# A change to a kernel

A Trainium2 kernel in Tile for eight cores. Each change is traced through the code before it is run; then its result is given, and at the end why.

## The inputs

From the reference program:

~~~python
kernel_name = 'mk_flamingo_gated_d1_seqx_r4_b3d528'
~~~

The reference program's inputs, by name, type and shape, before any split over the cores:

~~~text
x: bfloat16 [4, 512, 256]
ctx_1024: bfloat16 [4, 512, 256]
g_xattn: bfloat16 [1]
g_ffn: bfloat16 [1]
L0_xattn_W_kv: bfloat16 [256, 512]
L0_xattn_W_q: bfloat16 [256, 256]
L0_xattn_W_proj: bfloat16 [256, 256]
L0_xattn_b_proj: bfloat16 [256]
L0_ffn_gate_w: bfloat16 [8, 256]
L0_ffn_w_up: bfloat16 [8, 768, 256]
L0_ffn_w_down: bfloat16 [8, 256, 384]
L0_ffn_sg_gate: bfloat16 [384, 256]
L0_ffn_sg_up: bfloat16 [384, 256]
L0_ffn_sg_down: bfloat16 [256, 384]
~~~

## The kernel

This version passes the check below.

~~~python
import concourse.bass as bass
from concourse import bass_isa, mybir
from concourse.masks import make_identity
BF = mybir.dt.bfloat16
F32 = mybir.dt.float32
ALU = mybir.AluOpType
ACT = mybir.ActivationFunctionType
EPS = 1e-5
SUM_LO = 1e-25
SUM_HI = 1e30
CORES = ("core_a", "core_b", "hbm")
def input_shard_spec():
    return {
        "x": (("core_a", "core_b"), "hbm", None),
        "ctx_1024": (("core_a", "core_b"), None, None),
        "L0_ffn_w_up": (CORES, None, None),
        "L0_ffn_w_down": (CORES, None, None),
    }
def kernel(tc, ins, outs):
    with (
        tc.sbuf_pool(name="const", bufs=1) as cp,
        tc.sbuf_pool(name="work", bufs=2) as wp,
        tc.psum_pool(name="ps_s", bufs=2) as ps_s,
        tc.psum_pool(name="ps_acc", bufs=2) as ps_acc,
        tc.psum_pool(name="ps_w", bufs=2) as ps_w,
        tc.manual_schedule(engines={mybir.EngineType.PE, mybir.EngineType.Activation, mybir.EngineType.DVE, mybir.EngineType.Pool}),
    ):
        body(tc, ins, outs, cp, wp, ps_s, ps_acc, ps_w)
def body(tc, ins, outs, cp, wp, ps_s, ps_acc, ps_w):
    nc = tc.nc
    V, G, A, T, S = nc.vector, nc.gpsimd, nc.scalar, nc.tensor, nc.sync
    out = outs[0]
    n = 128
    def load(eng, shape, src, name):
        t = cp.tile(shape, BF, name=name)
        eng.dma_start(out=t[:], in_=src)
        return t
    x_src = ins["x"][0].rearrange("(t p) d -> p t d", p=128)
    ctx_src = ins["ctx_1024"][0].rearrange("(t p) d -> p t d", p=128)
    kv_src = ins["L0_xattn_W_kv"][:].rearrange("(t p) d -> p t d", p=128)
    x_sb = cp.tile([128, 2, 256], BF, name="x_sb")
    ctx_sb = cp.tile([128, 4, 256], BF, name="ctx_sb")
    wkv = cp.tile([128, 2, 512], BF, name="wkv")
    S.dma_start(out=x_sb[:, 0], in_=x_src[:, 0])
    A.dma_start(out=ctx_sb[:, 0:2], in_=ctx_src[:, 0:2])
    S.dma_start(out=wkv[:, :, 0:256], in_=kv_src[:, :, 0:256])
    A.dma_start(out=ctx_sb[:, 2:4], in_=ctx_src[:, 2:4])
    wq = load(S, [128, 2, 256], ins["L0_xattn_W_q"][:].rearrange("(t p) d -> p t d", p=128), "wq")
    S.dma_start(out=wkv[:, :, 256:512], in_=kv_src[:, :, 256:512])
    S.dma_start(out=x_sb[:, 1], in_=x_src[:, 1])
    up_e = load(S, [128, 6, 256], ins["L0_ffn_w_up"][0].rearrange("(t p) d -> p t d", p=128), "up_e")
    dn_e = load(S, [128, 2, 384], ins["L0_ffn_w_down"][0].rearrange("(t p) f -> p t f", p=128), "dn_e")
    gate_s = load(S, [128, 3, 256], ins["L0_ffn_sg_gate"][:].rearrange("(t p) d -> p t d", p=128), "gate_s")
    up_s = load(S, [128, 3, 256], ins["L0_ffn_sg_up"][:].rearrange("(t p) d -> p t d", p=128), "up_s")
    dn_s = load(S, [128, 2, 384], ins["L0_ffn_sg_down"][:].rearrange("(t p) f -> p t f", p=128), "dn_s")
    wp_sb = load(S, [128, 2, 256], ins["L0_xattn_W_proj"][:].rearrange("(t p) d -> p t d", p=128), "wp_sb")
    bp = cp.tile([128, 256], BF, name="bp")
    G.memset(bp[:], 0.0)
    S.dma_start(out=bp[0:1], in_=ins["L0_xattn_b_proj"][:].unsqueeze(0))
    gw = cp.tile([128, 256], BF, name="gw")
    G.memset(gw[:], 0.0)
    S.dma_start(out=gw[0:8], in_=ins["L0_ffn_gate_w"][:])
    gg = cp.tile([128, 2], BF, name="gg")
    S.dma_start(out=gg[:, 0:1], in_=ins["g_xattn"][:].partition_broadcast(128))
    S.dma_start(out=gg[:, 1:2], in_=ins["g_ffn"][:].partition_broadcast(128))
    ident = cp.tile([128, 128], BF, name="ident")
    make_identity(nc, ident[:])
    nhalf = cp.tile([128, 2], F32, name="nhalf")
    G.memset(nhalf[:], -0.5)
    warm = cp.tile([128, 2], F32, name="warm")
    A.activation(out=warm[:], in_=nhalf[:], func=ACT.Exp)
    mask = cp.tile([128, 8], F32, name="mask")
    G.memset(mask[:], 1.0)
    G.affine_select(out=mask[:], in_=mask[:], compare_op=ALU.is_ge, fill=0.0, base=0, pattern=[[-16, 8]], channel_multiplier=1)
    G.affine_select(out=mask[:], in_=mask[:], compare_op=ALU.is_ge, fill=0.0, base=15, pattern=[[16, 8]], channel_multiplier=-1)
    maskb = cp.tile([128, 8], BF, name="maskb")
    G.tensor_copy(maskb[:], mask[:])
    zer = cp.tile([128, 512], BF, name="zer")
    V.memset(zer[:], 0.0)
    Vp = cp.tile([128, 4, 16, 32], BF, name="Vp")
    sf = cp.tile([128, 4, 512], F32, name="sf")
    pr = cp.tile([128, 4, 512], BF, name="pr")
    mx2 = cp.tile([128, 2, 512], F32, name="mx2")
    oT = cp.tile([128, 128], BF, name="oT")
    onesb = cp.tile([128, 128], BF, name="onesb")
    G.memset(onesb[:], 1.0)
    Va = cp.tile([128, 4, 16, 17], BF, name="Va")
    G.memset(Va[:, :, :, 16:17], 1.0)
    th = cp.tile([128, 2], F32, name="th")
    def rstd_of(mv, k):
        rs = wp.tile([128, 2], F32, name="rs")
        V.tensor_scalar(rs[:, 0:k], mv[:, 0:k, 1], EPS, None, ALU.add)
        G.tensor_tensor(rs[:, 0:k], rs[:, 0:k], nhalf[:, 0:k], ALU.pow)
        return rs
    xn = cp.tile([128, 2, 256], BF, name="xn")
    ln = {}
    def ln1a(t):
        st = wp.tile([128, 1, 6], F32, name="st")
        mv = wp.tile([128, 1, 2], F32, name="mv")
        V.bn_stats(st[:, 0], x_sb[:, t])
        V.bn_aggr(mv[:, 0], st[:, 0])
        ln[t] = mv, rstd_of(mv, 1)
    def ln1b(t):
        mv, rs1 = ln[t]
        V.tensor_scalar(xn[:, t], x_sb[:, t], mv[:, 0, 0:1], rs1[:, 0:1], ALU.subtract, ALU.mult)
    ctxT = cp.tile([128, 2, 512], BF, name="ctxT")
    def ctrans(kh):
        pt = ps_s.tile([128, 2, 2, 128], BF, name="pt", tag="s")
        for k in range(2):
            for c in range(2):
                T.transpose(pt[:, c, k], ctx_sb[:, 2 * kh + k, c * 128 : (c + 1) * 128], ident[:])
        A.copy(ctxT[:, :, kh * 256 : (kh + 1) * 256], pt[:].rearrange("p c k q -> p c (k q)"))
    xnT = cp.tile([128, 2, 256], BF, name="xnT")
    KT = cp.tile([128, 2, 512], BF, name="KT")
    QT = cp.tile([128, 2, 256], BF, name="QT")
    QTm = cp.tile([128, 2, 8, 256], BF, name="QTm")
    def kproj(g, lo, hi, eng):
        pk = ps_w.tile([128, 512], F32, name="pk", tag="w")
        for c in range(2):
            T.matmul(pk[:, lo:hi], lhsT=wkv[:, c, g * 128 : (g + 1) * 128], rhs=ctxT[:, c, lo:hi], start=c == 0, stop=c == 1)
        (A.copy if eng is A else V.tensor_copy)(KT[:, g, lo:hi], pk[:, lo:hi])
    def xtrans(t):
        pt = ps_w.tile([128, 2, 128], BF, name="pt", tag="w")
        for c in range(2):
            T.transpose(pt[:, c], xn[:, t, c * 128 : (c + 1) * 128], ident[:])
        V.tensor_copy(xnT[:, :, t * n : (t + 1) * n], pt[:])
    def qproj(g):
        pq = ps_acc.tile([128, n], F32, name="pq", tag="acc")
        for c in range(2):
            T.matmul(pq[:], lhsT=wq[:, c, g * 128 : (g + 1) * 128], rhs=xnT[:, c, 0:n], start=c == 0, stop=c == 1)
        return pq
    def qproj1():
        pq = ps_w.tile([128, 2, n], F32, name="pq1", tag="w")
        for g in range(2):
            for c in range(2):
                T.matmul(pq[:, g], lhsT=wq[:, c, g * 128 : (g + 1) * 128], rhs=xnT[:, c, n:], start=c == 0, stop=c == 1)
        V.tensor_copy(QT[:, :, n:], pq[:])
    def qmask(g, t, hq, eng, src=None):
        sl = slice(t * n, (t + 1) * n)
        src = QT[:, g, sl] if src is None else src[:]
        hs = slice(4 * hq, 4 * hq + 4)
        eng.tensor_tensor(QTm[:, g, hs, sl], src.unsqueeze(1).to_broadcast([128, 4, n]), maskb[:, hs].unsqueeze(2).to_broadcast([128, 4, n]), ALU.mult)
    def vproj(kk):
        pv = ps_w.tile([128, 2, 256], F32, name="pv", tag="w")
        for j in range(2):
            k = 2 * kk + j
            for c in range(2):
                T.matmul(pv[:, j], lhsT=ctxT[:, c, k * 128 : (k + 1) * 128], rhs=wkv[:, c, 256:512], start=c == 0, stop=c == 1)
        V.tensor_copy(Va[:, 2 * kk : 2 * kk + 2, :, 0:16], pv[:].rearrange("p j (h d) -> p j h d", d=16))
    pes = {}
    Os = [None, None]
    def sunit(ti, u, go=True):
        q, kh = divmod(u, 2)
        g, hq = divmod(q, 2)
        s = ps_s.tile([128, 2, 4, n], F32, name="s", tag="s")
        for j in range(2):
            k = 2 * kh + j
            T.matmul(s[:, j], lhsT=KT[:, g, k * 128 : (k + 1) * 128], rhs=QTm[:, g, 4 * hq : 4 * hq + 4, ti * n : (ti + 1) * n], start=True, stop=True)
        pes[ti, u] = s
        if go:
            eunit(ti, u)
    def eunit(ti, u):
        s = pes[ti, u]
        pe = wp.tile([128, 2, 4, n], BF, name="pe", bufs=8)
        A.activation(out=pe[:], in_=s[:], func=ACT.Exp, scale=0.25)
        pes[ti, u] = pe
    def pvunit(ti, q):
        if q == 0:
            Os[ti] = ps_acc.tile([128, 16, 17], F32, name="O", tag="acc")
        for hh in range(4):
            h = 4 * q + hh
            for k in range(4):
                T.matmul(Os[ti][:, h], lhsT=pes[ti, 2 * q + k // 2][:, k % 2, hh], rhs=Va[:, k, h], start=k == 0, stop=k == 3)
    mine = [cp.tile([128, 768], BF, name=f"mine{k}") for k in range(3)]
    wall = [cp.tile([128, 8, 768], BF, name=f"wall{k}") for k in range(3)]
    wsh = cp.tile([128, 3, 768], BF, name="wsh")
    ofin = [cp.tile([128, 256], BF, name=f"ofin{k}") for k in range(2)]
    oall = [cp.tile([128, 8, 256], BF, name=f"oall{k}") for k in range(2)]
    PIECES = [(0, 0, 128)] + [(1, lo, lo + 32) for lo in (0, 32, 64, 96)]
    gT = cp.tile([128, 2, 8], BF, name="gT")
    def wpiece(dst, gate, up, dn, ft, evac=True):
        pw = ps_w.tile([128, 6, 128], BF, name="pw", tag="w")
        for gu, src in ((0, gate), (1, up)):
            for c in range(2):
                T.transpose(pw[:, 2 * gu + c], src[:, ft, c * 128 : (c + 1) * 128], ident[:])
        for c in range(2):
            T.transpose(pw[:, 4 + c], dn[:, c, ft * 128 : (ft + 1) * 128], ident[:])
        if evac:
            V.tensor_copy(dst, pw[:].rearrange("p a b -> p (a b)"))
        return pw
    with tc.collective(
        replica_groups=[list(range(8))],
        shared_outs=[w[:] for w in wall] + [oall[k][lo:hi] for k, lo, hi in PIECES],
        sems=8,
    ) as cc:
        def own(ft):
            wpiece(mine[ft][:], up_e[:, 0:3], up_e[:, 3:6], dn_e, ft)
            inc = cc.remote_dma_broadcast_einops(wall[ft][:], mine[ft][:], remote_sem=cc.sems[ft], repeat="R p f -> S p R f")
            cc.wait_inc(cc.sems[ft], inc, acquire=[wall[ft][:]])
        def shared(ft, evac=True):
            return wpiece(wsh[:, ft], gate_s, up_s, dn_s, ft, evac)
        def shared_evac(ft, pw):
            V.tensor_copy(wsh[:, ft], pw[:].rearrange("p a b -> p (a b)"))
        def gates():
            pg = ps_w.tile([128, 2, 128], BF, name="pg", tag="w")
            for c in range(2):
                T.transpose(pg[:, c], gw[:, c * 128 : (c + 1) * 128], ident[:])
            V.tensor_copy(gT[:], pg[:, :, 0:8])
        x1s = [cp.tile([128, 256], F32, name=f"x1_{k}") for k in range(2)]
        xTs = [cp.tile([128, 2, n], BF, name=f"xT_{k}") for k in range(2)]
        xcs = [cp.tile([128, 8, 2, n], BF, name=f"xc_{k}") for k in range(2)]
        combs = [cp.tile([128, 8], BF, name=f"comb_{k}") for k in range(2)]
        tmp = {}
        def check(ti):
            sums = Os[ti][:, :, 16]
            cl = wp.tile([128, 16], F32, name="cl")
            V.tensor_scalar(cl[:], sums, SUM_LO, SUM_HI, ALU.max, ALU.min)
            bad = wp.tile([128, 16], BF, name="bad")
            V.tensor_tensor(bad[:], cl[:], sums, ALU.not_equal)
            tmp["bad", ti] = bad
        def flag(ti):
            pn = ps_w.tile([128, 16], F32, name="pn", tag="w")
            T.matmul(pn[:], lhsT=onesb[:], rhs=tmp["bad", ti][:], start=True, stop=True)
            fl = wp.tile([1, 1], mybir.dt.int32, name="fl")
            V.tensor_reduce(fl[:], pn[0:1, :], axis=mybir.AxisListType.X, op=ALU.max)
            tmp["fl", ti] = fl
        def guard(ti):
            reg = nc.values_load(tmp["fl", ti][0:1, 0:1], engines=[mybir.EngineType.PE, mybir.EngineType.Activation, mybir.EngineType.DVE, mybir.EngineType.Pool])
            with tc.If(reg != 0):
                exact(ti, tmp[ti])
        def exact(ti, On):
            V.memset(Vp[:], 0.0)
            V.tensor_copy(Vp[:, :, :, 0:17], Va[:])
            for q in range(4):
                g, hq = divmod(q, 2)
                for k in range(4):
                    ss = ps_w.tile([128, 512], F32, name="ss", tag="w")
                    T.matmul(ss[:], lhsT=KT[:, g, k * 128 : (k + 1) * 128], rhs=QTm[:, g, 4 * hq : 4 * hq + 4, ti * n : (ti + 1) * n], start=True, stop=True)
                    V.tensor_copy(sf[:, k], ss[:])
                V.tensor_tensor(mx2[:], sf[:, 0:2], sf[:, 2:4], ALU.max)
                V.tensor_tensor(mx2[:, 0], mx2[:, 0], mx2[:, 1], ALU.max)
                G.partition_all_reduce(mx2[:, 1], mx2[:, 0], 128, bass_isa.ReduceOp.max)
                V.tensor_tensor(sf[:], sf[:], mx2[:, 1].unsqueeze(1).to_broadcast([128, 4, 512]), ALU.subtract)
                A.activation(out=sf[:], in_=sf[:], func=ACT.Tanh, scale=0.125)
                V.tensor_scalar(sf[:], sf[:], -1.0, 1.0, ALU.mult, ALU.add)
                V.reciprocal(sf[:], sf[:])
                V.tensor_scalar(pr[:], sf[:], 2.0, -1.0, ALU.mult, ALU.add)
                po = ps_w.tile([128, 4, n], F32, name="po", tag="w")
                for k in range(4):
                    T.matmul(po[:], lhsT=Vp[:, k, 4 * q : 4 * q + 4], rhs=pr[:, k], start=k == 0, stop=k == 3)
                for h in range(4):
                    V.tensor_copy(oT[32 * h : 32 * h + 32], po[32 * h : 32 * h + 32, h])
                pt = ps_w.tile([128, 4, 32], BF, name="ptx", tag="w")
                T.transpose(pt[:].rearrange("p h d -> p (h d)"), oT[:], ident[:])
                rx = wp.tile([128, 4, 1], F32, name="rx")
                V.reciprocal(rx[:], pt[:, :, 16:17])
                V.tensor_tensor(On[:, q * 64 : (q + 1) * 64].rearrange("p (h d) -> p h d", d=16), pt[:, :, 0:16], rx[:].to_broadcast([n, 4, 16]), ALU.mult)
        def mid1r(ti):
            rec = wp.tile([128, 16, 1], F32, name="rec")
            V.reciprocal(rec[:], Os[ti][:, :, 16:17])
            tmp[ti] = rec
        def mid1(ti):
            O = Os[ti]
            rec = tmp[ti]
            On = wp.tile([128, 256], BF, name="On")
            V.tensor_tensor(On[:].rearrange("p (h d) -> p h d", d=16), O[:, :, 0:16], rec[:].to_broadcast([n, 16, 16]), ALU.mult)
            tmp[ti] = On
        def copyT(ti, dst, src):
            (V.tensor_copy if ti == 0 else A.copy)(dst, src)
        def mid1b(ti):
            pt = ps_w.tile([128, 2, 128], BF, name="pt2", tag="w")
            for c in range(2):
                T.transpose(pt[:, c], tmp[ti][:, c * 128 : (c + 1) * 128], ident[:])
            OnT = wp.tile([128, 2, n], BF, name="OnT")
            copyT(ti, OnT[:], pt[:])
            tmp[ti] = OnT
        def mid2(ti):
            pp = ps_w.tile([128, 256], F32, name="pp", tag="w")
            T.matmul(pp[:], lhsT=onesb[:], rhs=bp[:], start=True, stop=False)
            for c in range(2):
                T.matmul(pp[:], lhsT=tmp[ti][:, c], rhs=wp_sb[:, c], start=False, stop=c == 1)
            x1 = x1s[ti]
            V.scalar_tensor_tensor(x1[:], pp[:], th[:, 0:1], x_sb[:, ti], ALU.mult, ALU.add)
            st2 = wp.tile([128, 1, 6], F32, name="st2")
            mv2 = wp.tile([128, 1, 2], F32, name="mv2")
            V.bn_stats(st2[:, 0], x1[:])
            V.bn_aggr(mv2[:, 0], st2[:, 0])
            rs2 = rstd_of(mv2, 1)
            tmp[ti] = mv2, rs2
        def mid2b(ti):
            mv2, rs2 = tmp[ti]
            x1 = x1s[ti]
            xn2 = wp.tile([128, 256], BF, name="xn2")
            V.tensor_scalar(xn2[:], x1[:], mv2[:, 0, 0:1], rs2[:, 0:1], ALU.subtract, ALU.mult)
            tmp[ti] = xn2
        def mid3(ti):
            pt = ps_w.tile([128, 2, 128], BF, name="pt3", tag="w")
            for c in range(2):
                T.transpose(pt[:, c], tmp[ti][:, c * 128 : (c + 1) * 128], ident[:])
            V.tensor_copy(xTs[ti][:], pt[:])
        def mid4(ti):
            pl = ps_w.tile([128, 8], F32, name="pl", tag="w")
            for c in range(2):
                T.matmul(pl[:], lhsT=xTs[ti][:, c], rhs=gT[:, c], start=c == 0, stop=c == 1)
            m8 = wp.tile([128, 8], F32, name="m8")
            V.max(m8[:], pl[:])
            nb = wp.tile([128, 1], F32, name="nb")
            V.tensor_scalar(nb[:], m8[:, 0:1], m8[:, 1:2], -0.5, ALU.add, ALU.mult)
            sel = wp.tile([128, 8], F32, name="sel")
            V.tensor_scalar(sel[:], pl[:], m8[:, 1:2], 0.5, ALU.is_ge, ALU.mult)
            sg = wp.tile([128, 8], F32, name="sg")
            A.activation(out=sg[:], in_=pl[:], func=ACT.Tanh, bias=nb[:])
            tmp[ti] = sg, sel
        def mid4b(ti):
            sg, sel = tmp[ti]
            V.scalar_tensor_tensor(combs[ti][:], sg[:], 1.0, sel[:], ALU.add, ALU.mult)
        def mid5(ti, hf, mult=True):
            pc = ps_w.tile([128, 4, n], F32, name="pc", tag="w")
            for q in range(4):
                e = 4 * hf + q
                T.matmul(pc[:, q], lhsT=combs[ti][:, e : e + 1].to_broadcast([n, 128]), rhs=ident[:], start=True, stop=True)
            tmp["pc", ti, hf] = pc
            if not mult:
                return
            for k in range(2):
                mid5k(ti, hf, k)
        def mid5k(ti, hf, k):
            pc = tmp["pc", ti, hf]
            V.tensor_tensor(xcs[ti][:, 4 * hf : 4 * hf + 4, k], pc[:], xTs[ti][:, k].unsqueeze(1).to_broadcast([128, 4, n]), ALU.mult)
        order = [(8, f) for f in range(3)] + [(e, f) for lo in (0, 4) for f in range(3) for e in range(lo, lo + 4)]
        Ys = [None, None]
        hhs = {}
        done = [0, 0]
        def W(e, f):
            return wsh[:, f] if e == 8 else wall[f][:, e]
        def gu_mm(ti, us, big):
            ug = g_mm(ti, us, big)
            u_mm(ti, ug)
            return ug
        def g_mm(ti, us, big=True):
            m = 4 if big else 2
            gu = (ps_s if big else ps_w).tile([128, 2, m, n], F32, name="gu", tag="s" if big else "w")
            for ui, (e, f) in enumerate(us):
                w = W(e, f)
                for k in range(2):
                    T.matmul(gu[:, 0, ui], lhsT=w[:, k * 128 : (k + 1) * 128], rhs=xTs[ti][:, k], start=k == 0, stop=k == 1)
            return us, gu
        def u_mm(ti, ug):
            us, gu = ug
            for ui, (e, f) in enumerate(us):
                w = W(e, f)
                for k in range(2):
                    r = xTs[ti][:, k] if e == 8 else xcs[ti][:, e, k]
                    T.matmul(gu[:, 1, ui], lhsT=w[:, 256 + k * 128 : 256 + (k + 1) * 128], rhs=r, start=k == 0, stop=k == 1)
        def silu(ug):
            us, gu = ug
            nu = len(us)
            h1 = wp.tile([128, 4, n], F32, name="h1", bufs=3)
            A.activation(out=h1[:, :nu], in_=gu[:, 0, :nu], func=ACT.Silu)
            return us, gu, h1
        def mul(ug):
            us, gu, h1 = ug
            nu = len(us)
            hh = wp.tile([128, 4, n], BF, name="hh", bufs=4)
            V.tensor_tensor(hh[:, :nu], h1[:, :nu], gu[:, 1, :nu], ALU.mult)
            return us, hh
        def silu_t(ug):
            us, gu = ug
            nu = len(us)
            tt = wp.tile([128, 4, n], F32, name="tt")
            A.activation(out=tt[:, :nu], in_=gu[:, 0, :nu], func=ACT.Tanh, scale=0.5)
            return us, gu, tt
        def mul_t(ug):
            us, gu, tt = ug
            nu = len(us)
            hh = wp.tile([128, 4, n], BF, name="hh", bufs=4)
            h1 = wp.tile([128, 4, n], F32, name="h1", bufs=3)
            V.scalar_tensor_tensor(h1[:, :nu], tt[:, :nu], 1.0, gu[:, 0, :nu], ALU.add, ALU.mult)
            V.scalar_tensor_tensor(hh[:, :nu], h1[:, :nu], 0.5, gu[:, 1, :nu], ALU.mult, ALU.mult)
            return us, hh
        def y_unit(ti, uh):
            us, hh = uh
            if Ys[ti] is None:
                Ys[ti] = ps_acc.tile([128, 256], F32, name="Y", tag="acc")
            for ui, (e, f) in enumerate(us):
                T.matmul(Ys[ti][:], lhsT=hh[:, ui], rhs=W(e, f)[:, 512:768], start=done[ti] == 0, stop=done[ti] == 26)
                done[ti] += 1
        def fin(ti):
            V.scalar_tensor_tensor(ofin[ti][:], Ys[ti][:], th[:, 1:2], x1s[ti][:], ALU.mult, ALU.add)
            dst = out.rearrange("b (h t) d -> t (b h) d", h=2)
            for j, (k, lo, hi) in enumerate(PIECES):
                if k == ti:
                    inc = cc.remote_dma_broadcast_einops(oall[k][lo:hi], ofin[k][lo:hi], remote_sem=cc.sems[3 + j], repeat="R p f -> S p R f")
                    cc.wait_inc(cc.sems[3 + j], inc, acquire=[oall[k][lo:hi]])
                    S.dma_start(out=dst[k * n + lo : k * n + hi], in_=oall[k][lo:hi])
        def spin(k):
            dm = ps_acc.tile([128, 512], F32, name="dm", tag="acc")
            for _ in range(k):
                T.matmul(dm[:], lhsT=zer[:, 0:128], rhs=zer[:], start=True, stop=True)
        spin(6)
        ln1a(0)
        ln1b(0)
        ctrans(0)
        ctrans(1)
        xtrans(0)
        kproj(0, 0, 256, A)
        pq = qproj(0)
        kproj(0, 256, 512, A)
        qmask(0, 0, 0, V, pq)
        pq1 = qproj(1)
        V.tensor_copy(QT[:, 1, 0:n], pq1[:])
        sunit(0, 0)
        qmask(0, 0, 1, V, pq)
        sunit(0, 1)
        ln1a(1)
        kproj(1, 0, 512, V)
        ln1b(1)
        qmask(1, 0, 0, G)
        qmask(1, 0, 1, G)
        sunit(0, 2)
        vproj(0)
        sunit(0, 3)
        vproj(1)
        xtrans(1)
        sunit(0, 4)
        sunit(0, 5)
        own(0)
        pvunit(0, 0)
        qproj1()
        sunit(0, 6)
        for g in range(2):
            for hq in range(2):
                qmask(g, 1, hq, V if g + hq == 0 else G)
        pvunit(0, 1)
        own(1)
        sunit(0, 7)
        gates()
        own(2)
        sunit(1, 0)
        pvunit(0, 2)
        sunit(1, 1)
        pvunit(0, 3)
        check(0)
        mid1r(0)
        A.activation(out=th[:], in_=gg[:], func=ACT.Tanh)
        sunit(1, 2)
        flag(0)
        mid1(0)
        shared(0)
        guard(0)
        mid1b(0)
        sunit(1, 3)
        mid2(0)
        pvunit(1, 0)
        sunit(1, 4)
        shared(1)
        sunit(1, 5)
        pvunit(1, 1)
        sunit(1, 6)
        mid2b(0)
        mid3(0)
        p2 = shared(2, False)
        mid4(0)
        shared_evac(2, p2)
        sunit(1, 7)
        pvunit(1, 2)
        mid4b(0)
        mid5(0, 0)
        u0 = gu_mm(0, order[0:3], True)
        u0 = silu(u0)
        groups = [order[i : i + 4] for i in range(3, 27, 4)]
        prev = None
        for i, us in enumerate(groups):
            g = g_mm(0, us)
            if i == 0:
                pvunit(1, 3)
            u_mm(0, g)
            g = silu(g)
            if i == 0:
                y0u = mul(u0)
            if i == 1:
                y_unit(0, y0u)
                check(1)
                mid1r(1)
                flag(1)
                mid1(1)
            if i == 2:
                guard(1)
                mid1b(1)
            if i == 5:
                mid3(1)
            cur = mul(g)
            if i == 4:
                mid2b(1)
            if i == 3:
                mid2(1)
            if i == 1:
                mid5(0, 1)
            if i > 0:
                y_unit(0, prev)
            prev = cur
        groups = [order[0:3]] + [order[i : i + 4] for i in range(3, 23, 4)]
        mid4(1)
        a = silu(gu_mm(1, groups[0], True))
        mid4b(1)
        b = g_mm(1, groups[1])
        mid5(1, 0)
        y_unit(0, prev)
        u_mm(1, b)
        b = silu(b)
        a = mul(a)
        fin(0)
        b = mul(b)
        c = g_mm(1, groups[2])
        y_unit(1, a)
        u_mm(1, c)
        c = mul(silu(c))
        mid5(1, 1, False)
        mid5k(1, 1, 0)
        y_unit(1, b)
        d = gu_mm(1, groups[3], True)
        d = mul(silu(d))
        mid5k(1, 1, 1)
        y_unit(1, c)
        prev = d
        for us in groups[4:]:
            cur = mul(silu(gu_mm(1, us, True)))
            y_unit(1, prev)
            prev = cur
        e0 = mul(silu(gu_mm(1, order[23:25], False)))
        e1 = mul(silu(gu_mm(1, order[25:27], False)))
        y_unit(1, prev)
        y_unit(1, e0)
        y_unit(1, e1)
        fin(1)
~~~

## The check

Each version is built for the chip and then run in the instruction-level simulator with its race detector on. The run must end, and the outputs must be finite and agree with the reference within bounds. A version can fail by a data race, a semaphore race, a deadlock, NaN or inf, wrong values, a read of memory that it has not written, or a refusal by the build. The simulator fills memory that was never written with NaN and refuses most reads of bytes that still belong to an earlier tile. Tile gives a tile its slot at its first write; tiles of one tag take their slots in the order in which the code first writes them, while other ready work may be reordered; a deadlock over slots is found when the kernel is built.

## Change 1, to the kernel above

~~~diff
--- before.py
+++ after.py
@@ -324,9 +324,14 @@
                 return
             for k in range(2):
                 mid5k(ti, hf, k)
-        def mid5k(ti, hf, k):
+        def mid5k(ti, hf, ep):
             pc = tmp["pc", ti, hf]
-            V.tensor_tensor(xcs[ti][:, 4 * hf : 4 * hf + 4, k], pc[:], xTs[ti][:, k].unsqueeze(1).to_broadcast([128, 4, n]), ALU.mult)
+            V.tensor_tensor(
+                xcs[ti][:, 4 * hf + 2 * ep : 4 * hf + 2 * ep + 2],
+                pc[:, 2 * ep : 2 * ep + 2].unsqueeze(2).to_broadcast([128, 2, 2, n]),
+                xTs[ti][:].unsqueeze(1).to_broadcast([128, 2, 2, n]),
+                ALU.mult,
+            )
         order = [(8, f) for f in range(3)] + [(e, f) for lo in (0, 4) for f in range(3) for e in range(lo, lo + 4)]
         Ys = [None, None]
         hhs = {}
@@ -446,9 +451,10 @@
         sunit(1, 2)
         flag(0)
         mid1(0)
-        shared(0)
+        p0 = shared(0, False)
         guard(0)
         mid1b(0)
+        shared_evac(0, p0)
         sunit(1, 3)
         mid2(0)
         pvunit(1, 0)
@@ -469,38 +475,42 @@
         u0 = gu_mm(0, order[0:3], True)
         u0 = silu(u0)
         groups = [order[i : i + 4] for i in range(3, 27, 4)]
-        prev = None
-        for i, us in enumerate(groups):
-            g = g_mm(0, us)
-            if i == 0:
-                pvunit(1, 3)
-            u_mm(0, g)
-            g = silu(g)
-            if i == 0:
-                y0u = mul(u0)
-            if i == 1:
-                y_unit(0, y0u)
-                check(1)
-                mid1r(1)
-                flag(1)
-                mid1(1)
-            if i == 2:
-                guard(1)
-                mid1b(1)
-            if i == 5:
-                mid3(1)
-            cur = mul(g)
-            if i == 4:
-                mid2b(1)
-            if i == 3:
-                mid2(1)
-            if i == 1:
-                mid5(0, 1)
-            if i > 0:
-                y_unit(0, prev)
-            prev = cur
+        g = g_mm(0, groups[0])
+        pvunit(1, 3)
+        u_mm(0, g)
+        g = silu(g)
+        u0 = mul(u0)
+        h0 = mul(g)
+        g1 = silu(gu_mm(0, groups[1], True))
+        y_unit(0, u0)
+        check(1)
+        mid1r(1)
+        flag(1)
+        mid1(1)
+        mid5(0, 1, False)
+        y_unit(0, h0)
+        g2 = silu(gu_mm(0, groups[2], True))
+        guard(1)
+        mid1b(1)
+        h1 = mul(g1)
+        mid5k(0, 1, 0)
+        mid5k(0, 1, 1)
+        y_unit(0, h1)
+        g3 = silu(gu_mm(0, groups[3], True))
+        h2 = mul(g2)
+        mid2(1)
+        y_unit(0, h2)
+        h3 = mul(g3)
+        g4 = silu(gu_mm(0, groups[4], True))
+        y_unit(0, h3)
+        h4 = mul(g4)
+        mid2b(1)
+        g5 = silu(gu_mm(0, groups[5], True))
+        mid3(1)
+        y_unit(0, h4)
+        mid4(1)
+        prev = mul(g5)
         groups = [order[0:3]] + [order[i : i + 4] for i in range(3, 23, 4)]
-        mid4(1)
         a = silu(gu_mm(1, groups[0], True))
         mid4b(1)
         b = g_mm(1, groups[1])
@@ -517,10 +527,10 @@
         c = mul(silu(c))
         mid5(1, 1, False)
         mid5k(1, 1, 0)
+        mid5k(1, 1, 1)
         y_unit(1, b)
         d = gu_mm(1, groups[3], True)
         d = mul(silu(d))
-        mid5k(1, 1, 1)
         y_unit(1, c)
         prev = d
         for us in groups[4:]:
~~~

### Trace

1. The diff, hunk by hunk.
 - `mid5k` takes `ep` in place of `k`: one call now covers two experts and both k halves, reading `pc` (PSUM, tag "w") and `xTs`, writing `xcs`.
 - `shared(0)` becomes `p0 = shared(0, False)`, with `shared_evac(0, p0)` after `guard(0)` and `mid1b(0)`. One "w" slot stays held longer.
 - The ti=0 expert loop is unrolled and reordered: tags "s", "w", "acc", "h1", "hh". `mid5(0, 1, False)` holds a "w" slot across `guard(1)` and `mid1b(1)`, and `mid4(1)` moves before `prev = mul(g5)`.
 - `mid5k(1, 1, 1)` moves before `y_unit(1, b)`.

2. Indices of the new `mid5k`. For hf=1, ep=0 the output is `xcs[ti][:, 4:6]`, shape [128,2,2,128]. Input one is `pc[:, 0:2].unsqueeze(2)`, so each expert column repeats over k. Input two is `xTs[ti][:].unsqueeze(1)`, so both k halves repeat over experts. Element (e,k,t) is pc[e,t]·xT[k,t], the old product. ep=0 and ep=1 together write experts 4..7, both k. `mid5` with `mult=True` still loops over 0 and 1, so hf=0 writes 0..3 in full.

3. Legality. The pc operand has free dims with steps (128, 0, 1) and counts (2, 2, 128). The Trainium skill gives this instruction three 3-D patterns, and describes partitions as a separate channel count beside the step/count pairs, so three free dims fit. Only `pc` is in PSUM; the second input is SBUF bf16, and the output is SBUF bf16, so neither the single-PSUM-input rule nor the 4-byte PSUM write rule is touched. The pc slice for ep=1 starts 1024 bytes into its bank, which is aligned.

4. `p0` across `guard(0)`: can slots run out? "w" has two buffers. First writes in order: `pn`, `p0`, then in the If 16 `ss`, 4 `po` and 4 `ptx` tiles, then `pt2`. `pn` is read last by `V.tensor_reduce(fl[:], pn[0:1, :], ...)`, ahead of `p0`, so one slot is available to `exact`. `p0` is released only by a DVE copy after the If.

5. Can `exact` run on one slot? Each `ss` is copied by `V.tensor_copy(sf[:, k], ss[:])` before the next `ss` is written. `po` is written after the fourth `ss` copy and emptied into `oT` by four copies. `ptx` needs `oT`, and its last reader is the `On` multiply; then the next q starts. Never do two of these tiles have to live together. Slots come from a free pool, so the second `ss` can take the slot that the first returned. A strict rotation would hand it `p0`'s slot, whose release stands behind it in DVE order, and that would be a cycle. The described allocation is by free slot, so the question closes that way, with some residual risk.

6. After the If, `pt2` takes the free slot; `copyT(0, ...)` empties it on DVE and `shared_evac(0, p0)` follows. PE's `pt2` transposes do not need `p0` released. `wsh[:, 0]` is written well before its first reader, `gu_mm(0, order[0:3], True)`.

7. `pc` across `guard(1)` is the same shape: `pn`, `pc`, exact's 24 tiles, `pt2`. `pn` is reduced in `flag(1)` before `pc` is written. After the If, `pt2` goes through `A.copy`, which waits on PE only. Then `mid5k(0, 1, 0)` and `mid5k(0, 1, 1)` release `pc` ahead of `mid2`'s `pp`. `combs[0]` was written by `mid4b(0)` earlier.

8. Tag "s" in the unrolled loop. `u0` holds slot A and group 0 slot B. `u0 = mul(u0)` frees A for group 1; `h0 = mul(g)` frees B for group 2. `h1 = mul(g1)` stands before group 3's matmuls, `h2` before group 4's, `h3` before group 5's, `h4` before `a`, and `prev = mul(g5)` before `b`. Every needed release precedes the new first write in program order, so no engine waits on its own later work.

9. SBUF tags. "h1" has 3 buffers: u0, g, g1, then g2 reuses u0's, already read by `mul(u0)`. At most g1 and g2 are live there. "hh" has 4: u0, h0, h1, h2; h3 reuses u0's, and `y_unit(0, u0)` is long before it. At the end a and b are live with h4 and prev already consumed. The Python names `h1`, `h2` in the body do not alter tags, since tiles carry `name=`, and `silu` has its own local.

10. Accumulation in Y0. `done[0]` runs: u0 gives 0..2, h0 3..6, h1 7..10, h2 11..14, h3 15..18, h4 19..22, `y_unit(0, prev)` 23..26. Start falls at 0 and stop at 26 as the code tests. Y0 needs O0's "acc" slot; O0's last reads are `check(0)`, `mid1r(0)` and `mid1(0)`, earlier. Y1 needs O1's, read by `mid1(1)` before.

11. Are experts ready? groups[0..2] are experts 0..3 for f=0,1,2, and need hf=0 only. groups[3..5] are experts 4..7, first read in `g3`, after both `mid5k(0, 1, ·)`. For ti=1, groups[4] is the first with experts 4..7, and both `mid5k(1, 1, ·)` precede it.

12. The `tmp[1]` chain: `mid1r` stores rec, `mid1` On, `guard` passes On to `exact`, `mid1b` stores OnT, `mid2` the pair, `mid2b` xn2, `mid3` reads it, `mid4` stores sg and sel, `mid4b` reads them. The order is intact; `pvunit(1, 3)` still completes O1 before `check(1)`. `mid4(1)`'s `pl` follows `pt3`, and `mid5(1, 0)`'s `pc` comes after `pl`'s DVE and ACT reads.

13. Weighing. Values, shapes and bank use all agree with the old arithmetic, and ordering between engines stays under Tile's dependency tracking. No remote semaphore changes. The riskiest place is a "w" tile held across `exact`; it closes because each inner tile is emptied, by `V.tensor_copy(sf[:, k], ss[:])` and its kin, before the next is written, leaving one slot enough. The forecast is a pass, with a build deadlock over "w" as the main alternative.

Verdict before the run: it passes the check (chance of passing: 73 in 100).

### Result

The version deadlocked.

~~~text
concourse.bass_interp.DeadlockException: Deadlock detected!
Tile ss_470 (needed by I-467, BassTileConditionalBlock from kernel.py::229) is waiting for a slot of tag 'w' of pool 'ps_w' (bufs=2); only 1 of that tag's slots is held (by pw_454), but this control-flow block can't start until as many are free as its body uses.
If the tiles on a line above must be live at the same time, raise bufs= for their tag or give some of them another tag.
Core 0, ins I-607, InstMatmult from kernel.py::273 deadlocked waiting for instruction I-503, InstTensorTensor from kernel.py::257 to complete in instruction I-607
Core 0, ins I-607, InstMatmult from kernel.py::273 deadlocked waiting for instruction I-537, InstTensorTensor from kernel.py::257 to complete in instruction I-607
Core 0, ins I-607, InstMatmult from kernel.py::273 deadlocked waiting for instruction I-602, InstMatmult from kernel.py::254 to start in instruction I-607
Core 0, ins I-607, InstMatmult from kernel.py::273 deadlocked waiting for instruction I-467, BassTileConditionalBlock from kernel.py::229 to start in instruction I-607
Core 0, ins I-608, InstMatmult from kernel.py::273 deadlocked waiting for instruction I-602, InstMatmult from kernel.py::254 to start in instruction I-608
Core 0, ins I-608, InstMatmult from kernel.py::273 deadlocked waiting for instruction I-607, InstMatmult from kernel.py::273 to start in instruction I-608
Core 0, ins I-610, InstTensorCopy from kernel.py::269 deadlocked waiting for instruction I-608, InstMatmult from kernel.py::273 to complete in instruction I-610
Core 0, ins I-610, InstTensorCopy from kernel.py::269 deadlocked waiting for instruction I-607, InstMatm
~~~

## Trying a fix

The first lines of the message say that the conditional block I-467 cannot start: it needs as many free slots of tag 'w' as its body uses, and `pw_454` holds one of the two. `p0 = shared(0, False)` writes that tile before `guard(0)`, while `shared_evac(0, p0)`, its releasing read, stands after the block. Block and copy therefore wait on each other. Emptying each inner tile before the next does not help, because the slots are counted at entry. I-607, I-608 and I-610 wait downstream; the last line is cut. `mid5(0, 1, False)` repeats the slip: its `pc` crosses `guard(1)` until `mid5k(0, 1, 1)`. One repair is to leave no 'w' tile live at either guard. First-writing both tiles after the guards does so and retains the delayed DVE reads; restoring the early evacuation would undo them.

~~~diff
--- before.py
+++ after.py
@@ -452,6 +452,6 @@
         flag(0)
         mid1(0)
+        guard(0)
         p0 = shared(0, False)
-        guard(0)
         mid1b(0)
         shared_evac(0, p0)
@@ -488,8 +488,8 @@
         flag(1)
         mid1(1)
-        mid5(0, 1, False)
         y_unit(0, h0)
         g2 = silu(gu_mm(0, groups[2], True))
         guard(1)
+        mid5(0, 1, False)
         mid1b(1)
         h1 = mul(g1)
~~~

At each guard only `pn` was written last under 'w', and its reduction precedes the block, so both slots can be free. Afterwards `pw` or `pc` takes one slot and `pt2` the other, two in all; `pp` waits for copies or multiplies that stand before it. Tags "s", "h1" and "hh" keep their counts. The main remaining risk is a second fault in the reordered loop or the new three-dimensional multiply, hidden by the deadlock; the recount finds none. Chance of passing: 88 in 100.

The patched version passed the check.

The run confirms that the build orders both guards and that the outputs agree; the version was not run on a chip. The patch cures the fault: neither `pw` nor `pc` is open across a guard, and the delayed DVE reads stay. It gives up issuing the transposes of `shared(0, False)` and the matmuls of `mid5(0, 1, False)` ahead of the guards. Neither hunk was tested alone, so the need for the second is not proven.

## Why change 1 failed

The rule comes from the message: a control-flow block "can't start until as many are free as its body uses". `exact` puts `ss`, `po` and `ptx` through a tag with `bufs=2`, so it asks for both slots, however few of its tiles live at once. The kernel before the change was protected by `shared(0)` evacuating at once, and by `mid5(0, 1)` coming with its products before `guard(1)`.

On a chip. The build stops while the instructions are being ordered, so no program exists and nothing reaches a chip.

The trace in hindsight. Step 5 went wrong. It counted the tiles of the body that live together, one at a time: "Never do two of these tiles have to live together". What counts is how many slots the body uses, since the block is scheduled as a single unit. It considered a cycle through `p0`'s release, but only under strict rotation, and set it aside because slots come from a free pool.

Step 7 repeated the claim for `pc` over `guard(1)`, and step 13 rested the pass on "leaving one slot enough". Step 6 followed `pt2` past a block that could not start.

The printed code showed the danger: `bufs=2`, many tiles of tag "w" inside the `If`, one tile of that tag open across it, and its only release after it. The old code never held one there. The pass of the patched version bears out steps 2, 8 and 10, on the indices, the "s" slots and the Y0 count, whose lines it keeps.

To carry over. When a change keeps a tile open across a runtime `If`, count the slots of its tag that the body uses as a whole, not the tiles live at one moment. Where the body itself first writes the tiles of that tag, as here, those slots must all be free before the block starts, so a release ordered after the block cannot supply one.
